# A change to a kernel

A Trainium2 kernel in raw Bass. Each change is traced through the code before it is run; then its result is given, and at the end why.

## The inputs

From the reference program:

~~~python
kernel_name = 'mk_perceiver_d1_seqx_r4_e4efa0'
~~~

The reference program's inputs, by name, type and shape:

~~~text
x: float32 [8, 64, 256]
ctx_1024: float32 [8, 1024, 256]
L0_xattn_Wq: float32 [256, 1024]
L0_xattn_Wkv: float32 [256, 2048]
L0_xattn_Wo: float32 [1024, 256]
L0_xattn_ln1_w: float32 [256]
L0_xattn_ln1_b: float32 [256]
L0_xattn_ln2_w: float32 [256]
L0_xattn_ln2_b: float32 [256]
L0_attn_norm_w: float32 [256]
L0_attn_norm_b: float32 [256]
L0_attn_W_in: float32 [256, 1024]
L0_attn_conv_w: float32 [512, 4]
L0_attn_conv_b: float32 [512]
L0_attn_x_proj_w: float32 [512, 33]
L0_attn_dt_w: float32 [512]
L0_attn_dt_b: float32 [512]
L0_attn_A_log: float32 [512, 16]
L0_attn_D: float32 [512]
L0_attn_W_out: float32 [512, 256]
L0_ffn_combine_weights: float32 [2048, 8]
L0_ffn_top_idx: int32 [512, 8]
L0_ffn_W1: float32 [8, 256, 1024]
L0_ffn_b1: float32 [8, 1024]
L0_ffn_W2: float32 [8, 1024, 256]
L0_ffn_b2: float32 [8, 256]
~~~

## The kernel

This version passes the check below. Parts that the changes do not touch are left out, as marked.

~~~python
from contextlib import ExitStack
import concourse.bass as bass
from concourse import mybir
F32 = mybir.dt.float32
F32R = mybir.dt.float32r
BF16 = mybir.dt.bfloat16
I32 = mybir.dt.int32
ALU = mybir.AluOpType
ACT = mybir.ActivationFunctionType
X = mybir.AxisListType.X
XY = mybir.AxisListType.XY
ds = bass.ds
P = 128
EPS = 1e-5
def perceiver_kernel(nc, x, ctx_in, Wq, Wkv, Wo, ln1_w, ln1_b, ln2_w, ln2_b,
                     norm_w, norm_b, W_in, conv_w, conv_b, x_proj_w, dt_w, dt_b, A_log, D_skip, W_out,
                     combine_w, top_idx, W1, b1, W2, b2, out):
    B, L, C = x.shape
    S = ctx_in.shape[1]
    INNER = Wq.shape[1]
    DH = 64
    HP = INNER // (2 * DH)
    CK = C // P
    SJ = S // P
    T = B * L
    TT = T // P
    BP = P // L
    DI = conv_w.shape[0]
    DT = DI // P
    TAPS = conv_w.shape[1]
    NS = A_log.shape[1]
    NX = x_proj_w.shape[1]
    E, _, FF = W1.shape
    FT = FF // P
    SC = top_idx.shape[0] // P
    RING = 4
    EG = E // RING
    ROUNDS = T // P
    SCALE = float(DH) ** -0.5
    GT = 4
    MISC = 8
    assert HP == MISC and C == 2 * P and P == 2 * L and SJ == 8 and TT * P == T == 512
    top = ExitStack()
    with top:
        def sem(name):
            return top.enter_context(nc.semaphore(name))
        def sb(stack, name, shape, dt=F32):
            return stack.enter_context(nc.sbuf_tensor(name, shape, dt))
        def row(v):
            return v.rearrange("(a d) -> a d", a=1)
# ... lines 51 to 53 left out
        psum = top.enter_context(nc.psum_tensor("psum", [P, 8, 512], F32))
# ... lines 55 to 109 left out
        def part(*shape):
            size = 1
            for n in shape:
                size *= n
            view = room[:, used[0]:used[0] + size]
            used[0] += size
            return view.rearrange("p (a b) -> p a b", b=shape[-1])
        win = part(CK, 2 * DI)
        wout = part(DT, C)
        NR = 64 + NX
# ... lines 120 to 140 left out
        before = sb(mam, "before", [P, P], BF16)
        ones = sb(mam, "ones", [P, P], BF16)
        valid = sb(mam, "valid", [P, TT, E], BF16)
        slot_of = sb(mam, "slot_of", [P, TT, E])
        most = sb(mam, "most", [P, 1])
        most_i = sb(mam, "most_i", [P, 1], I32)
        comb = sb(mam, "comb", [P, TT, E])
        coef = sb(mam, "coef", [P, TT, E])
# ... lines 149 to 206 left out
        TWO = psum[:, 0:2, :]
        CUT = 364
        LG_A, LG_B = psum[:, 0:2, 0:CUT], psum[:, 2, 0:S + L - 2 * CUT]
        TP, PV, OC, MB = [psum[:, 3, :], psum[:, 4, :]], psum[:, 5, 0:C], psum[:, 6, :], psum[:, 7, :]
        XB = (0, 1, 3, 6)
        GB = (0, 6)
# ... lines 213 to 236 left out
        r_idx, r_tab, r_oh, r_cnt, r_val, r_pre, r_pos, r_b1, r_b1e = (sem("r_" + n) for n in (
            "idx tab oh cnt val pre pos b1 b1e").split())
        (f_bn, f_stat, f_ln, f_hi_done, f_lo_done, f_hl, f_ct, f_cte, f_pick, f_turn, f_turned, f_cs, f_cse, f_gat, f_gate,
         f_h, f_he, f_o, f_os, f_oh, f_ol, f_sc, f_sce, f_b2, f_b2e, f_shift, f_all, f_fin, f_done) = (sem("f_" + n) for n in (
             "bn stat ln hi lo hl ct cte pick turn turned cs cse gat gate h he o os oh ol sc sce b2 b2e shift all fin done").split())
        def count(b, hp):
            return HP * b + hp + 1
        def back(b, slot, hp, n):
            if hp >= n:
                return b, slot, hp - n
            if isinstance(b, int) and b == 0:
                return None
            return b - 1, 1 - slot, hp - n + HP
        def apart(eng):
            eng.sem_inc(s_apart, 1)
        def misc_count(b, m):
            return MISC * b + m + 1
        def misc_dst(slot, m, hi):
            if m < 4:
                k, a = m // 2, m % 2
                return (qk_hi if hi else qk_lo)[slot][:, k, a * HP // 2:(a + 1) * HP // 2]\
                    .rearrange("p h a l -> p (h a l)")
            h, k = m % 4 // 2, m % 2
            return (kvt_hi if hi else kvt_lo)[slot][:, k, h * 512:(h + 1) * 512]
        first_groups = list(zip(list(range(4, MISC)) + list(range(4)), (7, 2, 0, 1, 3, 4, 5, 6)))
        def half(slot):
            return slice(slot * L, (slot + 1) * L)
        def all_steps(loops, body, drain):
            body(0, 0, True, None)
            with loops.Fori(0, B // 2 - 1) as p:
                body(2 * p + 1, 1, True, None)
                body(2 * p + 2, 0, True, p)
            body(B - 1, 1, False, None)
            drain(B, 0, B // 2 - 1)
        def longest_list(eng):
            eng.wait_ge(r_pos, 2)
            return eng.value_load(most_i[0:1, 0:1], min_val=0, max_val=T)
        def further_rounds(eng, longest, do_round):
            with eng.If(longest > P):
                with eng.Fori(1, ROUNDS) as r:
                    do_round(r)
        block = top.enter_context(nc.Block())
        @block.sync
        def _(sp):
            sp.dma_start(x_lat[:], x.rearrange("(t b) l c -> (b l) t c", b=BP)).then_inc(ld_xlat, 16)
            wkv = Wkv.rearrange("(k p) n -> p k n", p=P)
            sp.dma_start(wk_nat[:], wkv[:, :, 0:INNER]).then_inc(ld_wk, 16)
            for i, v in enumerate((ln2_w, ln2_b)):
                sp.dma_start(ln2wb[:, i, :], row(v).to_broadcast((P, C))).then_inc(ld_vec2, 16)
            sp.dma_start(ctx_nat[:], ctx_in[0].rearrange("(p j) c -> p j c", j=SJ)).then_inc(ld_ctx, 16)
            for i, v in enumerate((ln1_w, ln1_b)):
                sp.dma_start(ln1wb[:, i, :], row(v).to_broadcast((P, C))).then_inc(ld_vec, 16)
            sp.dma_start(wq_sb[:], Wq.rearrange("(k p) n -> p k n", p=P)).then_inc(ld_wq, 16)
            sp.dma_start(wv[:], wkv[:, :, INNER:2 * INNER]).then_inc(ld_wvo, 16)
            sp.dma_start(wo[:], Wo.rearrange("(h p) n -> p h n", p=P)).then_inc(ld_wvo, 16)
            sp.dma_start(x1[:], x.rearrange("(t b) l c -> (b l) t c", b=BP)).then_inc(ld_wvo, 16)
            with sp.Fori(1, B) as b:
                sp.wait_ge(s_misc, MISC * b)
                sp.wait_ge(s_klo, b)
# ... lines 296 to 304 left out
            sp.dma_start(convw[:], conv_w.rearrange("(k p) n -> p k n", p=P)).then_inc(ld_mam, 16)
            with nc.allow_non_contiguous_dma(reason="four short vectors"):
                for i, v in enumerate((conv_b, dt_w, dt_b, D_skip)):
                    sp.dma_start(dvec[:, i, :], v.rearrange("(k p) -> p k", p=P)).then_inc(ld_mam, 16)
            sp.dma_start(a_neg[:], A_log.rearrange("(k p) n -> p k n", p=P)).then_inc(ld_mam, 16)
            with nc.allow_non_contiguous_dma(reason="two short vectors"):
                for i, v in enumerate((norm_w, norm_b)):
                    sp.dma_start(nwb[:, i, :], v.rearrange("(k p) -> p k", p=P)).then_inc(ld_mam, 16)
            with nc.allow_non_contiguous_dma(reason="a short table"):
                sp.dma_start(idx_rows[:, 0, :].bitcast(I32).rearrange("p (j e) -> p j e", e=E),
                             top_idx.rearrange("(j p) e -> p j e", p=P)).then_inc(ld_idx, 16)
            def load_expert(e, i):
                sp.dma_start(w1[i][:], W1[ds(e, 1)].rearrange("a (k p) n -> p (a k) n", p=P)).then_inc(ld_e[i], 16)
                sp.dma_start(w2[i][:], W2[ds(e, 1)].rearrange("a (k p) n -> p (a k) n", p=P)).then_inc(ld_e[i], 16)
            sp.wait_ge(s_woe, B // 2)
            sp.dma_start(comb[:], combine_w[0:T, :].rearrange("(t p) e -> p t e", p=P)).then_inc(ld_comb, 16)
            sp.dma_start(b1_rows[:], b1.rearrange("e (f p) -> (e f) p", p=P)).then_inc(ld_comb, 16)
            sp.wait_ge(r_cnt, 1)
            sp.dma_start(b2_sb[:], b2).then_inc(ld_b2, 16)
            sp.wait_ge(m_conv, DT)
            sp.wait_ge(m_xz, 2 * DT)
            load_expert(0, 0)
            sp.wait_ge(m_scan, NS)
            load_expert(1, 1)
            load_expert(2, 2)
            sp.wait_ge(m_rd, NS)
            load_expert(3, 3)
            longest = longest_list(sp)
            for e in range(RING, E):
                sp.wait_ge(f_o, e - RING + 1)
                load_expert(e, e % RING)
            def more_loads(r):
                for e in range(E):
                    sp.wait_ge(f_o, E * r + e - RING + 1)
                    load_expert(e, e % RING)
            further_rounds(sp, longest, more_loads)
            for t in range(TT):
                sp.wait_ge(f_done, t + 1)
                sp.dma_start(out.rearrange("(t b) l c -> t (b l) c", b=BP)[t], res_nat[:, t, :]).then_inc(ld_out, 16)
            sp.wait_ge(ld_out, 16 * TT)
        @block.gpsimd
        def _(pool):
            done = [0]
            def link(ins):
                done[0] += 1
                ins.then_inc(s_pool, 1)
                pool.wait_ge(s_pool, done[0])
            link(pool.memset(ident[:], 0.0))
            link(pool.memset(q_cur[:], 0.0))
            pool.affine_select(out=ident[:], in_=ident[:], compare_op=ALU.not_equal, fill=1.0, base=0,
                               pattern=[[-1, P]], channel_multiplier=1).then_inc(s_id, 1)
            link(pool.memset(mhalf[:], -0.5))
            pool.wait_ge(s_pstat, 1)
            link(pool.tensor_scalar(lvar[:], lmv[:, :, 1], 1.0 + EPS, EPS * EPS, ALU.mult, ALU.add))
            link(pool.tensor_tensor(lscale[:], lvar[:], mhalf[:, 0:TT], ALU.pow))
            link(pool.tensor_tensor(lnm[:], lmv[:, :, 0], lscale[:], ALU.mult))
            pool.tensor_scalar(lshift[:], lnm[:], -1.0, 0.0, ALU.mult, ALU.add).then_inc(s_psc, 1)
            def queries(b):
                pool.wait_ge(s_misc, MISC * (b - 1) + 4)
                apart(pool)
                pool.wait_ge(s_lcur, 3 * b)
                apart(pool)
                for h in range(2):
                    rows = slice(h * DH, (h + 1) * DH)
                    pool.tensor_copy(q_cur[rows, :, h, :], q_t[rows, :, ds(b * L, L)]).then_inc(s_qcur, 1)
                    pool.wait_ge(s_qcur, 2 * b + h + 1)
            def latents(b, slot):
                rows = half(slot)
                flat = x_lat[:].rearrange("p t c -> p (t c)")
                pool.wait_ge(s_klo, b + 1)
                apart(pool)
                pool.tensor_copy(lat_cur[rows], flat[rows, ds((b - slot) * (C // BP), C)]).then_inc(s_lcur, 1)
                pool.wait_ge(s_lcur, 3 * b + 1)
                apart(pool)
                pool.tensor_scalar(cur_hi[rows], lat_cur[rows], 1.0, 0.0, ALU.mult, ALU.add).then_inc(s_lcur, 1)
                pool.wait_ge(s_lcur, 3 * b + 2)
                pool.tensor_tensor(cur_lo[rows], lat_cur[rows], cur_hi[rows].bitcast(F32), ALU.subtract)\
                    .then_inc(s_lcur, 1)
            def context(b, slot):
                pool.wait_ge(s_cmv, b + 1)
                apart(pool)
                pool.tensor_scalar(cvar[:], cmv[:, :, 1], 1.0, EPS, ALU.mult, ALU.add).then_inc(s_cvar, 1)
                pool.wait_ge(s_cvar, b + 1)
                pool.tensor_tensor(crstd[:], cvar[:], mhalf[:], ALU.pow).then_inc(s_crs, 1)
# ... lines 389 to 391 left out
                apart(pool)
                pool.tensor_scalar(cshift[:], cnm[:], -1.0, 0.0, ALU.mult, ALU.add).then_inc(s_csh, 1)
                pool.wait_ge(s_cz, b + 1)
                if isinstance(b, int) and b == 0:
                    pool.wait_ge(ld_vec, 32)
                shape = (P, SJ // 2, C)
                for h in range(2):
                    rows = ctx_nat[:, h * SJ // 2:(h + 1) * SJ // 2, :]
                    pool.tensor_tensor(rows, rows, ln1wb[:, 0:1, :].to_broadcast(shape), ALU.mult).then_inc(s_cw, 1)
                    pool.wait_ge(s_cw, 2 * b + h + 1)
                    pool.tensor_tensor(rows, rows, ln1wb[:, 1:2, :].to_broadcast(shape), ALU.add).then_inc(s_cn, 1)
                pool.wait_ge(s_cn, 2 * b + 2)
                if not (isinstance(b, int) and b < 2):
                    pool.wait_ge(s_pv, HP * (b - 1))
                apart(pool)
                pool.tensor_scalar(kvn_hi[slot][:], ctx_nat[:], 1.0, 0.0, ALU.mult, ALU.add).then_inc(s_khi, 1)
                pool.wait_ge(s_khi, b + 1)
                pool.tensor_tensor(kvn_lo[slot][:], ctx_nat[:], kvn_hi[slot][:].bitcast(F32), ALU.subtract)\
# ... lines 410 to 414 left out
            def body(b, slot, more, pair):
                if more:
                    queries(b + 1)
                    context(b + 1, 1 - slot)
                    latents(b + 1, 1 - slot)
                    pool.wait_ge(s_lcur, 3 * (b + 2))
            all_steps(pool, body, lambda b, slot, pair: None)
            link(pool.memset(wxp[:, :, NX:64], 0.0))
            pool.sem_inc(m_pad, 1)
            pool.wait_ge(s_woe, B // 2)
            link(pool.memset(thalf[:], -0.5))
            pool.memset(xpad[:, :, :, 0:TAPS - 1], 0.0).then_inc(m_pad, 1)
            pool.tensor_tensor(pair_r[:], ident[0:NR, 0:NX], ident[0:NR, 64:NR], ALU.add).then_inc(m_sel, 1)
            pool.wait_ge(m_stat, 1)
            link(pool.tensor_scalar(tvar2[:], tmv[:, :, 1], 1.0 + EPS, EPS * EPS, ALU.mult, ALU.add))
            pool.tensor_tensor(trstd2[:], tvar2[:], thalf[:], ALU.pow).then_inc(m_rs, 1)
            link(pool.tensor_scalar(tvar[:], tmv[:, :, 1], 1.0, EPS, ALU.mult, ALU.add))
            pool.tensor_tensor(trstd[:], tvar[:], thalf[:], ALU.pow).then_inc(m_rs, 1)
            link(pool.memset(ones[:], 1.0))
            link(pool.affine_select(out=before[:], in_=ones[:], compare_op=ALU.is_ge, fill=0.0, base=0,
                                    pattern=[[1, P]], channel_multiplier=-1))
            link(pool.iota(iota_i[:], pattern=[[1, P]], base=0, channel_multiplier=0))
            link(pool.tensor_copy(iota_f[:], iota_i[:]))
            pool.sem_inc(r_tab, 1)
            pool.wait_ge(r_pos, 2)
            link(pool.tensor_scalar(coef_hl[:, :, :, 0], coef[:], 1.0, 0.0, ALU.mult, ALU.add))
            pool.tensor_tensor(coef_hl[:, :, :, 1], coef[:], coef_hl[:, :, :, 0].bitcast(F32), ALU.subtract)\
                .then_inc(f_hl, 1)
# ... lines 443 to 454 left out
            pool.wait_ge(m_res, 1)
            pool.tensor_tensor(x1[:], x1[:], mres[:], ALU.add).then_inc(m_x1m, 1)
            pool.wait_ge(m_out, TT)
            link(pool.memset(fhalf[:], -0.5))
            pool.wait_ge(f_stat, 1)
            link(pool.tensor_scalar(fvar[:], fmv[:, :, 1], 1.0, EPS, ALU.mult, ALU.add))
            pool.tensor_tensor(frstd[:], fvar[:], fhalf[:], ALU.pow).then_inc(f_rs, 1)
        @block.vector
        def _(dve):
            done = [0]
            def link(ins):
                done[0] += 1
                ins.then_inc(s_dve, 1)
                dve.wait_ge(s_dve, done[0])
            def stats(src, st, mv, j_n):
                for j in range(j_n):
                    last = dve.bn_stats(st[:, j, :], src[:, j, :])
                link(last)
                for j in range(j_n):
                    last = dve.bn_aggr(mv[:, j, :], st[:, j, :])
                return last
            def ctx_stats(b, part):
                if part == 0:
                    dve.wait_ge(ld_ctx, 16 * (b + 1))
                for j in range(part * SJ // 2, (part + 1) * SJ // 2):
                    last = dve.bn_stats(cstat[:, j, :], ctx_nat[:, j, :])
                if part == 1:
                    last.then_inc(s_cst, 1)
                    dve.wait_ge(s_cst, b + 1)
                    apart(dve)
                    for j in range(SJ):
                        last = dve.bn_aggr(cmv[:, j, :], cstat[:, j, :])
                    last.then_inc(s_cmv, 1)
            def misc_lo(b, slot, m, turn=None, where=MB):
                dve.wait_ge(s_mhi, misc_count(b, m if turn is None else turn))
                dve.tensor_tensor(misc_dst(slot, m, False), where,
                                  misc_dst(slot, m, True).bitcast(F32), ALU.subtract).then_inc(s_mlo, 1)
            def ctx_scale(b):
                dve.wait_ge(s_csh, b + 1)
                for j in range(SJ):
                    last = dve.tensor_scalar(ctx_nat[:, j, :], ctx_nat[:, j, :], crstd[:, j:j + 1],
                                             cshift[:, j:j + 1], ALU.mult, ALU.add)
                last.then_inc(s_cz, 1)
            dve.wait_ge(ld_xlat, 16)
            stats(x_lat, lstat, lmv, TT).then_inc(s_pstat, 1)
            dve.wait_ge(s_psc, 1)
            for t in range(TT):
                last = dve.tensor_scalar(x_lat[:, t, :], x_lat[:, t, :], lscale[:, t:t + 1], lshift[:, t:t + 1],
                                         ALU.mult, ALU.add)
            link(last)
            dve.wait_ge(ld_vec2, 32)
            link(dve.tensor_tensor(x_lat[:], x_lat[:], ln2wb[:, 0:1, :].to_broadcast((P, TT, C)), ALU.mult))
            dve.tensor_tensor(x_lat[:], x_lat[:], ln2wb[:, 1:2, :].to_broadcast((P, TT, C)), ALU.add)\
                .then_inc(s_pln, 1)
            ctx_stats(0, 0)
# ... lines 510 to 515 left out
            def tail_lo(part, now):
                b, slot, hp = now
                u = hp % 2
                high, low, where, t0, t1 = {"A": (s_hA, s_lA, TP[0], 0, 4), "B": (s_hB, s_lB, TP[1], 4, 8),
                                            "C": (s_hC, s_lC, TP[0], 8, 9)}[part]
                dve.wait_ge(high, count(b, hp))
                rows = slice(0, P) if part != "C" else half(slot)
                dve.tensor_tensor(pt_lo[u][rows, t0:t1, :],
                                  where[rows, 0:(t1 - t0) * P].rearrange("p (t m) -> p t m", m=P),
                                  pt_hi[u][rows, t0:t1, :].bitcast(F32), ALU.subtract).then_inc(low, 1)
            def step(b, slot, hp, live, more, pair):
# ... lines 527 to 535 left out
                if p1:
# ... lines 537 to 540 left out
                    dve.tensor_tensor(den[sl1][:, hp1:hp1 + 1], den_part[sl1][:, hp1, 0:1],
                                      den_part[sl1][:, hp1, 1:2], ALU.add).then_inc(s_den, 1)
                    dve.wait_ge(s_den, count(b1_, hp1))
                    dve.reciprocal(rden[sl1][:, hp1:hp1 + 1], den[sl1][:, hp1:hp1 + 1]).then_inc(s_rd, 1)
                if p3:
                    dve.wait_ge(s_yt, count(p3[0], p3[2]))
                    dve.tensor_copy(y_t[:], OC[:, 0:C].rearrange("p (k m) -> p k m", k=CK)).then_inc(s_yte, 1)
                if slot == 0 and hp == 3 and pair is not None:
                    dve.wait_ge(s_wo, pair + 1)
                    dve.tensor_tensor(x1[:, ds(pair, 1), :], x1[:, ds(pair, 1), :], MB[:, 0:C].unsqueeze(1),
                                      ALU.add).then_inc(s_woe, 1)
                if p1:
                    tail_lo("C", p1)
# ... lines 554 to 559 left out
            def body(b, slot, more, pair):
                for hp in range(HP):
                    step(b, slot, hp, True, more, pair)
            def drain(b, slot, pair):
                step(b, slot, 0, False, False, pair)
                for hp in (1, 2, 3):
                    p3 = back(b, slot, hp, 3)
                    if p3[0] is not b:
                        dve.wait_ge(s_yt, count(p3[0], p3[2]))
                        dve.tensor_copy(y_t[:], OC[:, 0:C].rearrange("p (k m) -> p k m", k=CK)).then_inc(s_yte, 1)
                    if hp == 3:
                        dve.wait_ge(s_wo, pair + 1)
                        dve.tensor_tensor(x1[:, ds(pair, 1), :], x1[:, ds(pair, 1), :], MB[:, 0:C].unsqueeze(1),
                                          ALU.add).then_inc(s_woe, 1)
            dve.wait_ge(ld_wvo, 48)
            all_steps(dve, body, drain)
            dve.wait_ge(ld_idx, 16)
            index = idx_rows[:].bitcast(I32)
            dve.tensor_scalar(index[:, 1, :], index[:, 0, :], P - 1, None, ALU.bitwise_and)
            link(dve.tensor_scalar(index[:, 2, :], index[:, 0, :], P.bit_length() - 1, None, ALU.arith_shift_right))
            dve.wait_ge(s_woe, B // 2)
            dve.tensor_copy(place_f[:], index[:, 1, :])
# ... lines 582 to 588 left out
            dve.wait_ge(m_xt, 1)
            dve.tensor_scalar(xn_t[:, 0, :], psum[:, 0, :], nwb[:, 0, 0:1], nwb[:, 1, 0:1], ALU.mult, ALU.add)\
                .then_inc(m_xte, 1)
            dve.wait_ge(m_rs, 2)
# ... lines 593 to 602 left out
            for d in range(DT):
                dve.wait_ge(m_tap, d + 1)
                o = conv[:, d, :].rearrange("p (b l) -> p b l", l=L)
                for k in range(1, TAPS):
                    ins = dve.scalar_tensor_tensor(out=o, in0=xpad[:, d, :, k:k + L], scalar=convw[:, d, k:k + 1],
                                                   in1=o, op0=ALU.mult, op1=ALU.add)
                    if k < TAPS - 1:
                        link(ins)
                ins.then_inc(m_conv, 1)
            dve.wait_ge(r_cnt, 1)
            counts = psum[:, 7, 0:TT * E].rearrange("p (e t) -> p t e", t=TT)
            dve.tensor_scalar(valid[:], counts, 1.0, None, ALU.min).then_inc(r_val, 1)
            dve.wait_ge(ld_comb, 32)
            dve.tensor_tensor(coef[:], counts, comb[:], ALU.mult).then_inc(r_val, 1)
            def picks(r):
                if not isinstance(r, int):
                    dve.wait_ge(f_cs, r)
                    dve.wait_ge(f_gat, EG * CK * r)
                    apart(dve)
                    dve.tensor_scalar(slot_of[:], slot_of[:], -float(P), None, ALU.add).then_inc(f_shift, 1)
                    dve.wait_ge(f_shift, r)
                    apart(dve)
                dve.tensor_tensor(pick[:].rearrange("p t e s -> p (t e) s"),
                                  iota_f[:].unsqueeze(1).to_broadcast((P, TT * E, P)),
                                  slot_of[:].rearrange("p t e -> p (t e)").unsqueeze(2).to_broadcast((P, TT * E, P)),
                                  ALU.is_equal).then_inc(f_pick, 1)
            dve.wait_ge(m_dhi, 1)
            dve.tensor_tensor(dbc[64:NR, :], psum[64:NR, 2, :], dbc[64:NR, :].bitcast(F32), ALU.subtract).then_inc(m_dlo, 1)
            dve.wait_ge(r_pre, 1)
            link(dve.tensor_tensor(slot_of[:], psum[:, 7, 64:64 + TT * E].rearrange("p (t e) -> p t e", e=E),
                                   valid[:], ALU.mult))
            dve.tensor_scalar(slot_of[:], slot_of[:], 1.0, None, ALU.subtract).then_inc(r_pos, 1)
            link(dve.tensor_reduce(most[:], psum[:, 7, 128:128 + E], X, ALU.max))
            dve.tensor_copy(most_i[:], most[:]).then_inc(r_pos, 1)
            dve.wait_ge(r_pos, 2)
            picks(0)
            dve.wait_ge(m_dt0, 1)
            for d in range(DT):
                last = dve.tensor_scalar(state[0][:, d, :], psum[:, 5, :], dvec[:, 1, d:d + 1], dvec[:, 2, d:d + 1],
                                         ALU.mult, ALU.add)
            last.then_inc(m_dtu, 1)
            dve.wait_ge(m_dtu, 1)
            for d in range(DT):
                dve.wait_ge(m_dta, d + 1)
                dve.scalar_tensor_tensor(out=dts[:, d, :], in0=state[0][:, d, :], scalar=0.0, in1=read[1][:, d, :],
                                         op0=ALU.max, op1=ALU.add).then_inc(m_dts, 1)
                dve.wait_ge(m_dts, d + 1)
                dve.tensor_tensor(dtx[:, d, :], dts[:, d, :], xc[:, d, :], ALU.mult).then_inc(m_dtx, 1)
            dve.wait_ge(m_dtx, DT)
            dve.wait_ge(m_bs, 1)
            dve.tensor_tensor(drive[0][:], dtx[:], bmat[0][:].unsqueeze(1).to_broadcast((P, DT, T)), ALU.mult)\
                .then_inc(m_drv0, 1)
            for n in range(NS):
# ... lines 656 to 662 left out
                dve.tensor_tensor_scan(state[i][:].rearrange(flat), dec[i][:].rearrange(flat),
                                       drive[i][:].rearrange(flat), 0.0, ALU.mult, ALU.add).then_inc(m_scan, 1)
                dve.wait_ge(m_scan, n + 1)
                dve.wait_ge(m_c, n + 1)
# ... lines 667 to 671 left out
            for d in range(DT):
                dve.wait_ge(m_acc, NS + d)
                link(dve.scalar_tensor_tensor(out=conv[:, d, :], in0=xc[:, d, :], scalar=dvec[:, 3, d:d + 1],
                                              in1=psum[:, d, :], op0=ALU.mult, op1=ALU.add))
                dve.tensor_tensor(conv[:, d, :], conv[:, d, :], zs[:, d, :], ALU.mult).then_inc(m_y, 1)
            dve.wait_ge(m_x1m, 1)
            for t in range(TT):
                dve.wait_ge(m_yo, t + 1)
                dve.tensor_tensor(x1[:, t, :], x1[:, t, :], psum[:, 4 + t, 0:C], ALU.add).then_inc(m_out, 1)
            for t in range(TT):
                dve.wait_ge(m_out, t + 1)
# ... lines 683 to 696 left out
            def expert_round(r):
                dve.wait_ge(f_cs, r + 1)
                apart(dve)
                dve.tensor_reduce(coef_slot[:], psum[:, 4, 0:2 * E].rearrange("p (e h) -> p e h", h=2), X, ALU.add)\
                    .then_inc(f_cse, 1)
                dve.wait_ge(f_cse, r + 1)
                apart(dve)
                with dve.Fori(0, EG) as q:
                    for i in range(RING):
                        e = E * r + RING * q + i
                        dve.wait_ge(f_o, e + 1)
                        dve.tensor_scalar(o_s[:], psum[:, 4 + i % 2, 0:C], coef_slot[:, ds(RING * q + i, 1)], None,
                                          ALU.mult).then_inc(f_os, 1)
                        dve.wait_ge(f_oh, e + 1)
                        dve.tensor_tensor(o_lo[:], o_s[:], o_hi[:].bitcast(F32), ALU.subtract).then_inc(f_ol, 1)
                    dve.wait_ge(f_sc, EG * r + q + 1)
                    for k in range(CK):
                        dve.tensor_tensor(acc_t[:, k, :], acc_t[:, k, :], psum[:, 6 + k, :], ALU.add)\
                            .then_inc(f_sce, 1)
                    dve.wait_ge(f_sce, CK * (EG * r + q + 2))
            dve.wait_ge(f_b2e, CK)
            dve.sem_inc(f_sce, CK)
            longest = longest_list(dve)
            expert_round(0)
            def next_round(r):
                picks(r)
                expert_round(r)
            further_rounds(dve, longest, next_round)
            dve.sem_inc(f_all, ROUNDS)
            for t in range(TT):
                dve.wait_ge(f_fin, t + 1)
                dve.tensor_tensor(res_nat[:, t, :], x1[:, t, :], psum[:, t, 0:C], ALU.add).then_inc(f_done, 1)
        @block.scalar
        def _(act):
            for g in range(HP // 2):
                act.wait_ge(s_pwk, g + 1)
                act.activation(wk_t[:, 2 * g:2 * g + 2, :], TP[g % 2].rearrange("p (a c) -> p a c", c=C), ACT.Copy)\
                    .then_inc(s_pwke, 1)
            act.wait_ge(s_platt, 1)
            act.activation(latt[:], TWO, ACT.Copy).then_inc(s_pevac, 1)
            act.activation(latt_hi[:], TWO, ACT.Copy).then_inc(s_pevac, 1)
            for t in range(HP):
                act.wait_ge(s_pq, t + 1)
                act.activation(q_t[:, t, :], psum[:, 5 + t % 2, :], ACT.Copy).then_inc(s_pqe, 1)
            act.wait_ge(s_pqe, HP)
            act.wait_ge(s_id, 1)
# ... lines 743 to 745 left out
            def misc_hi(b, slot, m, turn=None, where=MB):
                act.wait_ge(s_misc, misc_count(b, m if turn is None else turn))
                act.activation(misc_dst(slot, m, True), where, ACT.Copy).then_inc(s_mhi, 1)
            def own_rows(b, slot):
                for src, dst in ((latt_hi, kvt_hi), (latt_lo, kvt_lo)):
                    act.activation(dst[slot][:, :, S:], src[:, :, ds(b * L, L)].bitcast(F32), ACT.Copy)\
                        .then_inc(s_own, 1)
# ... lines 753 to 757 left out
            def tail_hi(part, now):
                b, slot, hp = now
                u = hp % 2
                turned, high, where, t0, t1 = {"A": (s_tA, s_hA, TP[0], 0, 4), "B": (s_tB, s_hB, TP[1], 4, 8),
                                               "C": (s_tC, s_hC, TP[0], 8, 9)}[part]
                act.wait_ge(turned, count(b, hp))
                rows = slice(0, P) if part != "C" else half(slot)
                act.activation(pt_hi[u][rows, t0:t1, :],
                               where[rows, 0:(t1 - t0) * P].rearrange("p (t m) -> p t m", m=P), ACT.Copy)\
                    .then_inc(high, 1)
            def mean_value(now):
                b, slot, hp = now
                act.wait_ge(s_pv, count(b, hp))
                act.wait_ge(s_rd, count(b, hp))
                before = back(b, slot, hp, 1)
                if before:
                    act.wait_ge(s_yt, count(before[0], before[2]))
                act.activation(y_n[:], PV, ACT.Copy, scale=rden[slot][:, hp:hp + 1]).then_inc(s_y, 1)
            def keep_out(now, pair):
                b, slot, hp = now
                act.wait_ge(s_o, count(b, hp))
                if slot == 0 and pair is not None:
                    act.wait_ge(s_wo, pair + 1)
                act.activation(o_t[:, hp, slot * L:(slot + 1) * L], OC[:, C:C + L], ACT.Copy).then_inc(s_oe, 1)
# ... lines 782 to 807 left out
            def body(b, slot, more, pair):
                for hp in range(HP):
                    step(b, slot, hp, True, more, pair)
            def drain(b, slot, pair):
                step(b, slot, 0, False, False, None)
                for hp in (1, 2):
                    p3 = back(b, slot, hp, 3)
                    mean_value(p3)
                    keep_out(p3, None)
# ... lines 817 to 850 left out
            def b_row(n):
                act.wait_ge(m_b, n + 1)
                if n == 2:
                    act.wait_ge(m_drv0, 1)
                elif n > 2:
                    act.wait_ge(m_drv, n - 2)
                act.activation(bmat[n % 2][:], psum[:, 4, :], ACT.Copy).then_inc(m_bs, 1)
# ... lines 858 to 860 left out
            for n in range(NS):
# ... lines 862 to 872 left out
                        act.activation(zs[:, d, :], psum[:, XB[d % 4], :], ACT.Copy).then_inc(m_xze, 1)
                job = n - 5
                if 0 <= job < E:
                    act.wait_ge(f_turn, job + 1)
                    act.activation(pick_t[:, job, :], psum[:, 7, :], ACT.Copy).then_inc(f_turned, 1)
                elif job == E:
                    act.wait_ge(f_ct, 1)
                    act.activation(coef_t[:], psum[0:E, 7, :], ACT.Copy).then_inc(f_cte, 1)
                elif job == E + 1:
                    act.wait_ge(f_b2, 1)
                    act.activation(acc_t[:, 0, :], psum[:, 7, :], ACT.Copy).then_inc(f_b2e, 1)
                elif job == E + 2:
                    act.wait_ge(f_b2, 2)
                    act.activation(acc_t[:, 1, :], psum[:, 7, :], ACT.Copy).then_inc(f_b2e, 1)
                if n + 2 < NS:
                    b_row(n + 2)
            act.wait_ge(m_xze, 2 * DT)
            act.activation(zs[:], zs[:], ACT.Silu).then_inc(m_zs, 1)
            longest = longest_list(act)
            def turned(r, half):
                for e in range(half * RING, (half + 1) * RING):
                    act.wait_ge(f_turn, E * r + e + 1)
                    act.activation(pick_t[:, e, :], psum[:, 4 + e % RING, :], ACT.Copy).then_inc(f_turned, 1)
            def expert_round(r):
                for g in range(EG):
                    for k in range(CK):
                        act.wait_ge(f_gat, CK * EG * r + CK * g + k + 1)
                        act.activation(xg_t[:, k, g * RING:(g + 1) * RING, :],
                                       psum[:, GB[g] + k, :].rearrange("p (e s) -> p e s", s=P), ACT.Copy)\
                            .then_inc(f_gate, 1)
                with act.Fori(0, EG) as q:
                    for i in range(RING):
                        e = E * r + RING * q + i
                        for f in range(FT):
                            act.wait_ge(f_h, FT * e + f + 1)
                            act.activation(hid[:, f, :], psum[:, f % 4, 0:P], ACT.Gelu_apprx_tanh,
                                           bias=b1_t[:, ds(FT * (RING * q + i) + f, 1)]).then_inc(f_he, 1)
                        act.wait_ge(f_os, e + 1)
                        act.activation(o_hi[:], o_s[:], ACT.Copy).then_inc(f_oh, 1)
            for t in range(TT):
                act.wait_ge(f_ln, t + 1)
                act.activation(f_hi[:, t, :], f_nat[:, t, :], ACT.Copy).then_inc(f_hi_done, 1)
            expert_round(0)
            def next_round(r):
                turned(r, 0)
                turned(r, 1)
                expert_round(r)
            further_rounds(act, longest, next_round)
        @block.tensor
        def _(pe):
            pe.wait_ge(s_id, 1)
            pe.wait_ge(ld_wk, 16)
            for g in range(HP // 2):
                if g >= 2:
                    pe.wait_ge(s_pwke, g - 1)
                for a in range(2):
                    for k in range(CK):
                        last = pe.transpose(TP[g % 2][:, (2 * a + k) * P:(2 * a + k + 1) * P],
                                            wk_nat[:, k, (2 * g + a) * P:(2 * g + a + 1) * P], ident[:])
                last.then_inc(s_pwk, 1)
            pe.wait_ge(s_pln, 1)
            for k in range(CK):
                for t in range(TT):
                    last = pe.transpose(psum[:, k, t * P:(t + 1) * P], x_lat[:, t, k * P:(k + 1) * P], ident[:])
            last.then_inc(s_platt, 1)
            pe.wait_ge(s_pevac, 1)
# ... lines 939 to 946 left out
            def misc(b, slot, m, after=None, where=MB):
                if after is not None:
                    pe.wait_ge(s_woe, after)
                if not (isinstance(b, int) and b == 0):
                    pe.wait_ge(s_mlo, misc_count(b, m) - 1)
                if m < 4:
# ... lines 953 to 974 left out
            def logits(b, slot, hp):
                for k in range(CK):
                    for q, x_ in ((qk_hi, kvt_hi), (qk_hi, kvt_lo), (qk_lo, kvt_hi)):
                        w = q[slot][:, k, hp].rearrange("p a l -> p (a l)")
                        first, final = k == 0 and q is qk_hi and x_ is kvt_hi, k == CK - 1 and q is qk_lo
                        for n in range(3):
                            x0, x1_ = n * CUT, min((n + 1) * CUT, S + L)
                            last = pe.matmul(psum[:, n, 0:x1_ - x0], w, x_[slot][:, k, x0:x1_],
                                             start=first, stop=final)
                last.then_inc(s_lg, 1)
            def turn(now, part):
                b, slot, hp = now
                if part == "C":
# ... lines 988 to 994 left out
                    last.then_inc(s_tC, 1)
                    return
                before = back(b, slot, hp, 1)
                if before:
# ... lines 999 to 1004 left out
            def times_rows(now):
# ... lines 1006 to 1014 left out
                for j in range(SJ):
                    for w, x_ in ((pt_hi, kvn_hi), (pt_hi, kvn_lo), (pt_lo, kvn_hi)):
                        pe.matmul(PV, w[u][:, j, :], x_[slot][:, j, :],
                                  start=(j == 0 and w is pt_hi and x_ is kvn_hi), stop=False)
                rows = half(slot)
                for n, (w, x_) in enumerate(((pt_hi, cur_hi), (pt_hi, cur_lo), (pt_lo, cur_hi))):
                    last = pe.matmul(PV, w[u][rows, SJ, :], x_[rows], start=False, stop=(n == 2))
                last.then_inc(s_pv, 1)
            def turn_value(now):
                b, slot, hp = now
                pe.wait_ge(s_y, count(b, hp))
                before = back(b, slot, hp, 1)
                if before:
                    pe.wait_ge(s_oe, count(before[0], before[2]))
                for k in range(CK):
                    last = pe.transpose(OC[:, k * P:(k + 1) * P], y_n[:, k * P:(k + 1) * P], ident[:])
                last.then_inc(s_yt, 1)
            def head_out(now):
                b, slot, hp = now
                pe.wait_ge(s_yte, count(b, hp))
                for h in range(2):
                    for k in range(CK):
                        last = pe.matmul(OC[h * DH:(h + 1) * DH, C:C + L],
                                         wv[:, k, (2 * hp + h) * DH:(2 * hp + h + 1) * DH],
                                         y_t[:, k, h * L:(h + 1) * L], start=(k == 0), stop=(k == CK - 1))
                last.then_inc(s_o, 1)
            def out_proj(pair, seen, first=0, final=HP):
                pe.wait_ge(s_oe, HP * (2 * pair + 1) + final)
                pe.wait_ge(s_mlo, seen)
                for hp in range(first, final):
                    last = pe.matmul(MB[:, 0:C], o_t[:, hp, :], wo[:, hp, :], start=(hp == 0), stop=(hp == HP - 1))
                if final == HP:
                    last.then_inc(s_wo, 1)
            def step(b, slot, hp, live, more, pair):
# ... lines 1049 to 1056 left out
                if p1:
                    if not live:
                        pe.wait_ge(s_exp, count(p1[0], p1[2]))
                    turn(p1, "AB")
# ... lines 1061 to 1072 left out
            def body(b, slot, more, pair):
                for hp in range(HP):
                    step(b, slot, hp, True, more, pair)
            def drain(b, slot, pair):
                step(b, slot, 0, False, False, None)
                turn_value(back(b, slot, 1, 3))
                times_rows(back(b, slot, 1, 2))
                head_out(back(b, slot, 1, 3))
                out_proj(pair, MISC * B, 0, HP - 2)
                turn_value(back(b, slot, 2, 3))
                head_out(back(b, slot, 2, 3))
                out_proj(pair, MISC * B, HP - 2, HP)
# ... lines 1085 to 1093 left out
            def in_proj(t):
                if t >= 4:
                    pe.wait_ge(m_xze, t - 3)
                for k in range(CK):
                    last = pe.matmul(psum[:, XB[t % 4], :], win[:, k, t * P:(t + 1) * P], xn_t[:, k, :],
                                     start=(k == 0), stop=(k == CK - 1))
                last.then_inc(m_xz, 1)
# ... lines 1101 to 1110 left out
            def list_slots():
                pe.wait_ge(r_val, 2)
                upto = psum[:, 7, 64:64 + TT * E].rearrange("p (t e) -> p t e", e=E)
                pe.matmul(upto, before[:], valid[:], start=True, stop=False)
                for t in range(TT - 1):
                    pe.matmul(upto[:, t + 1:, :], ones[:], valid[:, t:t + 1, :].to_broadcast((P, TT - 1 - t, E)),
                              start=False, stop=(t == TT - 2))
                for t in range(TT):
                    last = pe.matmul(psum[:, 7, 128:128 + E], ones[:], valid[:, t, :], start=(t == 0),
                                     stop=(t == TT - 1))
                last.then_inc(r_pre, 1)
# ... lines 1122 to 1128 left out
            def spread(where, r):
                same = pair_r[:, r:r + 1].to_broadcast((NR, P))
                return pe.matmul(where, same, dbc[:], start=True, stop=True)
            pe.wait_ge(m_dlo, 1)
            pe.wait_ge(m_sel, 1)
# ... lines 1134 to 1138 left out
            def spread_in(n):
                if n >= 1:
                    pe.wait_ge(m_bs, n)
                spread(psum[:, 4, :], 1 + n).then_inc(m_b, 1)
            def spread_out(n):
                if n >= 2:
                    pe.wait_ge(m_rd, n - 1)
                spread(psum[:, 5 + n % 2, :], 1 + NS + n).then_inc(m_c, 1)
            def turn_pick(e, bank):
                for t in range(TT):
                    last = pe.transpose(psum[:, bank, t * P:(t + 1) * P], pick[:, t, e, :].bitcast(F32), ident[:])
                last.then_inc(f_turn, 1)
# ... lines 1151 to 1157 left out
            for n in range(NS):
# ... lines 1159 to 1171 left out
                if 0 <= job < E:
# ... lines 1173 to 1175 left out
                    else:
                        pe.wait_ge(f_turned, job)
                    turn_pick(job, 7)
                elif job == E:
                    pe.wait_ge(f_turned, E)
                    for t in range(TT):
                        last = pe.transpose(psum[0:E, 7, t * P:(t + 1) * P], coef[:, t, :], ident[:])
# ... lines 1183 to 1190 left out
            def turn_picks(r, half):
                for e in range(half * RING, (half + 1) * RING):
                    if half == 1:
                        pe.wait_ge(f_turned, E * r + e - RING + 1)
                    turn_pick(e, 4 + e % RING)
            pe.wait_ge(m_bs, NS)
            pe.wait_ge(m_rd, NS)
            pe.wait_ge(f_b2e, CK)
            for d in range(DT):
                pe.wait_ge(m_y, d + 1)
                for t in range(TT):
                    last = pe.matmul(psum[:, 4 + t, 0:C], conv[:, d, t * P:(t + 1) * P], wout[:, d, :],
                                     start=(d == 0), stop=(d == DT - 1))
                    if d == DT - 1:
                        last.then_inc(m_yo, 1)
            def slot_weights(r):
                pe.wait_ge(f_hl, 1)
                if not isinstance(r, int):
                    pe.wait_ge(f_turned, E * r + RING + 1)
                for e in range(E):
                    for t in range(TT):
                        last = pe.matmul(psum[:, 4, 2 * e:2 * e + 2], pick[:, t, e, :], coef_hl[:, t, e, :],
                                         start=(t == 0), stop=(t == TT - 1))
                last.then_inc(f_cs, 1)
            def expert_round(r):
                for g in range(EG):
                    for k in range(CK):
                        for t in range(TT):
                            for part in (f_hi, f_lo):
                                last = pe.matmul(psum[:, GB[g] + k, :], part[:, t, k * P:(k + 1) * P],
                                                 pick[:, t, g * RING:(g + 1) * RING, :].rearrange("p e s -> p (e s)"),
                                                 start=(t == 0 and part is f_hi), stop=(t == TT - 1 and part is f_lo))
                        last.then_inc(f_gat, 1)
                pe.wait_ge(f_gate, CK * (EG * r + 1))
                def to_tokens(q, i):
                    pe.wait_ge(f_ol, E * r + RING * q + i + 1)
                    if i == 0:
                        pe.wait_ge(f_gate, CK * EG * (r + 1))
                        pe.wait_ge(f_sce, CK * (EG * r + q + 1))
                    for k in range(CK):
                        for part in (o_hi, o_lo):
                            last = pe.matmul(psum[:, 6 + k, :], part[:, k * P:(k + 1) * P],
                                             pick_t[:, ds(RING * q + i, 1), :].rearrange("p e t -> p (e t)"),
                                             start=(i == 0 and part is o_hi), stop=(i == RING - 1 and part is o_lo))
                    return last
                apart(pe)
                with pe.Fori(0, EG) as q:
                    for i in range(RING):
                        e = E * r + RING * q + i
                        pe.wait_ge(ld_e[i], 32 * (EG * r + q + 1))
                        for f in range(FT):
                            if f >= 4:
                                pe.wait_ge(f_he, FT * e + f - 3)
                            for k in range(CK):
                                last = pe.matmul(psum[:, f % 4, 0:P], w1[i][:, k, f * P:(f + 1) * P],
                                                 xg_t[:, k, ds(RING * q + i, 1), :].rearrange("p e s -> p (e s)"),
                                                 start=(k == 0), stop=(k == CK - 1))
                            last.then_inc(f_h, 1)
                        if i > 0:
                            to_tokens(q, i - 1)
                        pe.wait_ge(f_he, FT * (e + 1))
                        if i == 0:
                            pe.wait_ge(f_cse, r + 1)
                        for f in range(FT):
                            last = pe.matmul(psum[:, 4 + i % 2, 0:C], hid[:, f, :], w2[i][:, f, :],
                                             start=(f == 0), stop=(f == FT - 1))
                        last.then_inc(f_o, 1)
                    to_tokens(q, RING - 1).then_inc(f_sc, 1)
            pe.wait_ge(m_out, TT)
            longest = longest_list(pe)
            slot_weights(0)
            pe.wait_ge(f_lo_done, TT)
            expert_round(0)
            def next_round(r):
                pe.wait_ge(f_pick, r + 1)
                pe.wait_ge(f_sce, CK * (EG * r + 1))
                turn_picks(r, 0)
                turn_picks(r, 1)
                slot_weights(r)
                expert_round(r)
            further_rounds(pe, longest, next_round)
            pe.wait_ge(f_all, ROUNDS)
            for t in range(TT):
                for k in range(CK):
                    last = pe.transpose(psum[:, t, k * P:(k + 1) * P], acc_t[:, k, t * P:(t + 1) * P], ident[:])
                last.then_inc(f_fin, 1)
_INS = ['x', 'ctx_1024', 'L0_xattn_Wq', 'L0_xattn_Wkv', 'L0_xattn_Wo', 'L0_xattn_ln1_w', 'L0_xattn_ln1_b',
        'L0_xattn_ln2_w', 'L0_xattn_ln2_b', 'L0_attn_norm_w', 'L0_attn_norm_b', 'L0_attn_W_in', 'L0_attn_conv_w',
        'L0_attn_conv_b', 'L0_attn_x_proj_w', 'L0_attn_dt_w', 'L0_attn_dt_b', 'L0_attn_A_log', 'L0_attn_D',
        'L0_attn_W_out', 'L0_ffn_combine_weights', 'L0_ffn_top_idx', 'L0_ffn_W1', 'L0_ffn_b1', 'L0_ffn_W2',
        'L0_ffn_b2']
_OUTS = [((8, 64, 256), 'float32')]
def kernel(**inputs):
    import numpy as _np
    import concourse.bacc as _bacc
    from concourse import mybir as _mybir
    from concourse.bass_utils import run_bass_kernel_spmd as _run
    nc = _bacc.Bacc("TRN2", target_bir_lowering=False, num_devices=1)
    arrays, args = {}, []
    for name in _INS:
        a = _np.ascontiguousarray(inputs[name])
        arrays[f"in_{name}_dram"] = a
        args.append(nc.dram_tensor(f"in_{name}_dram", a.shape, _mybir.dt.from_np(a.dtype), kind="ExternalInput").ap())
    for i, (shape, dtype) in enumerate(_OUTS):
        dt = _mybir.dt.from_np(_np.dtype(dtype))
        args.append(nc.dram_tensor(f"out_{i}_dram", shape, dt, kind="ExternalOutput").ap())
    perceiver_kernel(nc, *args)
    r = _run(nc, [arrays], core_ids=[0])
    got = tuple(r.results[0][f"out_{i}_dram"] for i in range(len(_OUTS)))
    return got[0]
~~~

## The check

Each version is built for the chip and then run in the instruction-level simulator with its race detector on. The run must end, and the outputs must be finite and agree with the reference within bounds. A version can fail by a data race, a semaphore race, a deadlock, NaN or inf, wrong values, a read of memory that it has not written, or a refusal by the build. The simulator fills memory that was never written with NaN and refuses most reads of bytes that still belong to an earlier tile.

## Change 1, to the kernel above

~~~diff
--- before.py
+++ after.py
@@ -272,7 +272,7 @@
             eng.wait_ge(r_pos, 2)
             return eng.value_load(most_i[0:1, 0:1], min_val=0, max_val=T)
         def further_rounds(eng, longest, do_round):
-            with eng.If(longest > P):
+            with eng.If(longest > 1):
                 with eng.Fori(1, ROUNDS) as r:
                     do_round(r)
         block = top.enter_context(nc.Block())
@@ -631,6 +631,7 @@
             dve.wait_ge(r_pre, 1)
             link(dve.tensor_tensor(slot_of[:], psum[:, 7, 64:64 + TT * E].rearrange("p (t e) -> p t e", e=E),
                                    valid[:], ALU.mult))
+            link(dve.scalar_tensor_tensor(out=slot_of[:], in0=valid[:], scalar=100.0, in1=slot_of[:], op0=ALU.mult, op1=ALU.add))
             dve.tensor_scalar(slot_of[:], slot_of[:], 1.0, None, ALU.subtract).then_inc(r_pos, 1)
             link(dve.tensor_reduce(most[:], psum[:, 7, 128:128 + E], X, ALU.max))
             dve.tensor_copy(most_i[:], most[:]).then_inc(r_pos, 1)
~~~

### Trace

1. Hunk 1 changes the `If` in `further_rounds` from `longest > P` to `longest > 1`. It touches the guard on sp, dve, act and pe around `Fori(1, ROUNDS)`, with ROUNDS = T // P = 4, so r = 1, 2, 3. Hunk 2 adds one linked DVE instruction on `slot_of` between the multiply by `valid` and the subtract of 1.0. It reads `valid` (BF16) and `slot_of` (F32), and adds one to `s_dve`.

2. Values in `slot_of`. `list_slots` makes an inclusive prefix count per expert. After the multiply, a token valid for expert e holds its rank 1..n_e, and others hold 0. The new line gives 100*1 + rank for valid tokens and 0 + 0 for the rest. After the subtract these are 100 + rank - 1 and -1, so slots start at 100 rather than 0.

3. Does every valid token still meet exactly one round? `picks(0)` compares `iota_f` (0..127) with `slot_of`; each later round subtracts P = 128 first. Rank 1 has slot 100, in round 0 column 100. Rank 28 has slot 127, round 0. Rank 29 has slot 128, round 1 column 0. Rank 156 has slot 255, round 1. Rank 157 is in round 2 and rank 285 is in round 3. The rounds cover slots 0..511, so ranks up to 412 are served. An expert with more than 412 of the 512 tokens would lose some; top_idx drawn for E = 8 experts likely gives counts far below 412. Invalid tokens stay at -1 and go to -129 and below, never matching.

4. Does the guard run the needed rounds? `most` comes from `psum[:, 7, 128:128 + E]`, the total of valid tokens per expert, unshifted by the new line. Slots reach past 127 only where a count is above 28. With `longest > 1` the loop runs whenever any expert has at least 2 tokens, a superset of that need. A count of 1 gives slot 100, served by round 0 alone. The guard is sufficient.

5. Do rounds 1 to 3 stand up when run? All four engines call `further_rounds` on `longest` read from `most_i[0:1, 0:1]` after `r_pos` reaches 2, so they branch alike. Loads: `load_expert(e, e % RING)` waits `f_o >= E*r + e - RING + 1`; for r = 1, e = 0 this is 5, meaning experts 0..4 of round 0 are done, so ring slot 0, last used by expert 4, is free. pe waits `ld_e[i] >= 32*(EG*r + q + 1)`; with EG = 2, r = 1, q = 0 this is 96, the third load of slot i. At r = 3, q = 1 it is 256, the eighth load. Two loads per round over four rounds supply this.

6. Picks overwrite in round r: dve waits `f_cs >= r` and `f_gat >= EG*CK*r`, 4 for r = 1, so slot_weights and gathers of round 0 have read `pick`. pe waits `f_pick >= r + 1` and `f_sce >= CK*(EG*r + 1)` = 6. `f_sce` starts at CK = 2 by `sem_inc`, then 4 per round, giving 6 after round 0. At r = 3 the wait is 14, met by 2 + 12. The turned waits: half 1 asks `f_turned >= E*r + e - RING + 1`, met by act's copies in order; `slot_weights` waits `E*r + RING + 1`, releasing bank 4.

7. Does the last tail rely on the round count? `dve.sem_inc(f_all, ROUNDS)` follows the `If`, and pe waits `f_all >= ROUNDS`; it is a constant either way. Final transposes follow the last `f_sce` wait on dve, since dve adds `f_all` after its loop.

8. Empty columns: in round 0 columns 0..99 gather zeros, so hidden values are finite, gelu of the bias. The output is scaled by `coef_slot`, which is zero there, and `pick_t` has a zero row. They contribute nothing. In later rounds the empty case is alike.

9. The added operands: `scalar_tensor_tensor` on DVE with SBUF inputs `valid` and `slot_of`, both [P, TT, E], starting at partition 0; an immediate scalar of 100.0. The same mixed read occurs in the multiply by `valid`. In-place, same shape. Is the read of `slot_of` ordered? The preceding multiply is in `link`, which waits `s_dve`; the Trainium skill's Vector engine page says a same-engine read after write needs such a wait, and it is there. The new line is linked too, so the subtract is ordered. `valid` was written under `r_val`; dve waits `r_pre`, which pe raises after waiting `r_val >= 2`.

10. Is `s_dve` consumed elsewhere by absolute value? The printed waits use only `done[0]` in `link`, which counts on. `valid` is only read, also by pe, so no conflict arises. Exactness: ranks plus 100 stay below 2^24.

11. Does regrouping alter the sums? Tokens shift columns; each product is the same and only accumulation order over rounds moves, by rounding. `acc_t` adds across rounds.

12. Weighing. Some lines of context, kernel, misc, step, times_rows and turn are left out, and none printed contradicts this. The riskiest access is the in-place `slot_of` update, closed by `link`; the riskiest path is rounds 1..3, closed by the `f_cs`, `f_gat`, `f_sce` and `f_o` waits. The remaining doubt is an expert with over 412 tokens and hazards in a seldom-run loop. The forecast is a pass.

Verdict before the run: it passes the check (chance of passing: 82 in 100).

### Result

The version failed with a data race.

~~~text
PsumBankConflict: PSUM bank conflict (core 0): PE WRITE(psum) and the earlier Activation READ(psum) both use PSUM bank 6, partitions 0-31, and nothing orders them: the earlier instruction is Activation instruction #758 and engine PE is only synchronized with Activation instructions through #756.
Prior Instruction I-3203 : ACT Activation wait:S[f_turn]>=R[Activation_tmp_3200] out=[dt.float32r@pick_t_set+3072:[[4096, 128], [1, 512]]] in=[dt.float32@psum_set+3072:[[4096, 128], [1, 512]], 0, 1, 0] func=ActivationFunctionType.Copy  update:S[f_turned]++1
Current Instruction I-6935 :  PE Matmult out=[dt.float32@psum_set+3072:[[4096, 128], [1, 512]]] in=[dt.float32r@pick_set+512:[[4096, 128], [1, 512]], dt.float32r@f_hi_set:[[1024, 128], [1, 128]]] start_tensor_calc=True stop_tensor_calc=False tile_size=(128, 128) tile_position=(0, 0) 
~~~

## Trying a fix

PE's write to bank 6 is the gather of `expert_round` with g = 1, k = 0, t = 0 (`pick_set+512` is expert 4; `GB[1]` is 6). Activation's read #758 is the copy of `turned` with e = 6 (`pick_t_set+3072`) from bank 4 + 6 % 4 = 6. In a later round PE's last wait before the gathers is `E * r + RING + 1` in `slot_weights`: it counts the copy with e = 4, #756, and frees bank 4 only. The copies with e = 6 and 7 may still read banks 6 and 7. The line `eng.If(longest > 1)` exposes this by running the loop. A repair has to make PE wait for all E copies before the g = 1 gathers. Raising this existing wait covers both banks and leaves round 0 alone.

~~~diff
--- before.py
+++ after.py
@@ -1208,5 +1208,5 @@
                 pe.wait_ge(f_hl, 1)
                 if not isinstance(r, int):
-                    pe.wait_ge(f_turned, E * r + RING + 1)
+                    pe.wait_ge(f_turned, E * r + E)
                 for e in range(E):
                     for t in range(TT):
~~~

Round 0 leaves `f_turned` at E and each later round adds E, so the new count includes the copies with e = 6 and 7. Activation needs only `f_turn` for them, and PE has issued all eight transposes before `slot_weights`, so no deadlock should arise. Bank 5 is covered too. The remaining risk is another hazard in the loop that this race hid; the printed waits on `f_sce`, `f_gate`, `f_o` and `f_cs` appear to cover the other reuse. Chance of passing: 86 in 100.

The patched version passed the check.

The run confirms the raised wait under the simulator; the patched version was not run on a chip. The patch cures the fault but adds more order than needed: `slot_weights` and the g = 0 gathers now also wait for copies 5 to 7. By the code, a wait for `E * r + E` before the g = 1 gathers would suffice if `slot_weights` keeps its wait for `E * r + RING + 1`. The try's "has to make PE wait for all E copies" is a little too strict: the k = 0 gather of that group needs the copies through e = 6, and only the k = 1 gather needs the one with e = 7. The forecast's "all eight transposes" should be eight `turn_pick` calls, 32 transposes.

## Why change 1 failed

The PSUM page of the Trainium skill says that accesses by two engines that overlap in time in one bank and quadrant raise an error, and that a colliding read mostly returns wrong data. In the passing kernel `If(longest > P)` likely skipped the loop, so its short wait never counted. Whether the two accesses would overlap on a chip is unclear (not run).

The trace in hindsight. Step 6 wrote "`slot_weights` waits `E*r + RING + 1`, releasing bank 4", correct as far as it goes, but did not ask who frees banks 6 and 7 before PE's next writes. No step set `GB = (0, 6)` beside `turn_pick(e, 4 + e % RING)`.

For r = 1 the wait was 13, while expert 6's copy brings `f_turned` to 15 and expert 7's to 16; the patched version waits for 16. The `f_gate` wait comes only after both groups of gathers.

Step 12 is false where it calls rounds 1..3 closed by the `f_cs`, `f_gat`, `f_sce` and `f_o` waits: none of them orders these copies before that write. The counts in steps 3, 5 and 6 recompute correctly.

To carry over. When a change makes a formerly skipped loop run, list for each PSUM bank and quadrant each access by one engine and the next access by another, reads and writes alike. Then check that a wait, or a chain of waits, orders the two: the value awaited must take in the increment of the earlier access, of a later one that is ordered after it, or one made at or behind an explicit drain of the earlier access's engine.
